# A change to a kernel

A Trainium2 kernel in raw Bass. Each change is traced through the code before it is run; then its result is given, and at the end why.

## The inputs

The reference program's inputs, by name, type and shape:

~~~text
x: float32 [8, 256, 256]
condB_tauraws: float32 [8]
cond_256: float32 [8, 64]
condB_bn2: float32 [8]
cond_1024: float32 [8, 256]
itok_B_0_2: int32 [8]
itok_B_0_6: int32 [8]
itok_B_0_63: int32 [8]
L0_cond_tau_ctx: float32 []
L0_cond_Wg: float32 [256, 512]
L0_cond_bg: float32 [256]
L0_cond_Wn1: float32 [64, 256]
L0_cond_bn1: float32 [64]
L0_cond_Wsoma: float32 [256, 256]
L0_cond_bsoma: float32 [256]
L0_cond_Wtemp: float32 [256, 256]
L0_cond_btemp: float32 [256]
L0_cond_Wout: float32 [256, 256]
L0_cond_gamma: float32 [256]
L0_cond_beta: float32 [256]
L0_attn_in_proj_w: float32 [256, 1056]
L0_attn_conv_k: float32 [4, 1, 1056]
L0_attn_conv_b: float32 [1056]
L0_attn_theta: float32 [1, 1, 32, 16, 1]
L0_attn_decay_slopes: float32 [28]
L0_attn_anchor_slopes: float32 [4]
L0_attn_score_scale: float32 [32]
L0_attn_deriv_logits: float32 [3]
L0_attn_W_re: float32 [16, 16]
L0_attn_W_im: float32 [16, 16]
L0_attn_norm_scale: float32 [32]
L0_attn_out_proj_w: float32 [512, 256]
L0_cond2_W1: float32 [256, 64]
L0_cond2_b1: float32 [64]
L0_cond2_v: float32 [64]
L0_ffn_gate_w: float32 [256, 8]
L0_ffn_ew1: float32 [8, 256, 512]
L0_ffn_ew2: float32 [8, 256, 512]
L0_ffn_ew3: float32 [8, 512, 256]
L0_ffn_sw1: float32 [256, 512]
L0_ffn_sw2: float32 [256, 512]
L0_ffn_sw3: float32 [512, 256]
L1_cond_down_w: float32 [8, 256, 128]
L1_cond_down_b: float32 [8, 128]
L1_cond_up_w: float32 [8, 128, 256]
L1_cond_up_b: float32 [8, 256]
L1_cond_ln_g: float32 [8, 256]
L1_cond_ln_b: float32 [8, 256]
L1_attn_wq: float32 [256, 256]
L1_attn_wk: float32 [256, 256]
L1_attn_wv: float32 [256, 256]
L1_attn_wo: float32 [256, 256]
L1_attn_gq: float32 [256]
L1_attn_gk: float32 [256]
L1_attn_gv: float32 [256]
L1_attn_go: float32 [256]
L1_cond2_W: float32 [64, 256, 256]
L1_cond2_b: float32 [64, 256]
L1_ffn_weight: float32 [256, 256]
L1_ffn_bias: float32 [256]
~~~

## The kernel

This version passes the check below. Parts that the changes do not touch are left out, as marked.

~~~python
from contextlib import ExitStack
import concourse.bass as bass
import numpy as np
from concourse import mybir
F32 = mybir.dt.float32
BF16 = mybir.dt.bfloat16
F16 = mybir.dt.float16
I32 = mybir.dt.int32
ACT = mybir.ActivationFunctionType
ALU = mybir.AluOpType
AX = mybir.AxisListType
P = 128
B, S, D = 8, 256, 256
# ... lines 14 to 16 left out
NS = T // P
DC = D // P
# ... lines 19 to 24 left out
TAPS = 4
# ... lines 26 to 31 left out
NH, HD = 16, 16
# ... lines 33 to 38 left out
VEC_COLS = [("tau", 1 + ND), ("deriv", 3), ("bg", DC), ("btemp", DC), ("bsoma", DC), ("gamma", DC), ("beta", DC),
            ("bn1", 1), ("bn2", 1), ("blend", DC * ND), ("conv_k", TAPS * 9), ("conv_b", 9), ("theta", IC),
            ("slope", 1), ("score_scale", 1), ("norm_re", 1), ("norm_im", 1), ("b1", 1), ("fbias", DC),
            ("eps5", 1), ("eps6", 1), ("half_pi", 1), ("zero", 1)]
# ... lines 43 to 48 left out
WEIGHTS = {
    "w_g": (P, (2 * DC, D)), "w_n1": (P, (DC, HID)), "w_n2": (HID, (ND,)), "w_soma": (P, (DC, D)),
    "w_temp": (P, (DC, D)), "w_out": (P, (DC, D)), "w_in": (P, (DC, C_IN)), "w_re": (P, (P,)), "w_im": (P, (P,)),
    "w_proj": (P, (IC, D)), "w_1": (P, (DC, HID)), "v_col": (HID, (1,)), "w_route": (P, (DC, NE)),
}
CONSTS = {
    "ident": (P, (P,)), "ones": (P, (1,)), "head_sum": (P, (IC, HEADS_B)),
    "pool_count": (P, (3, 2)), "dist": (HEADS_B, (S,)), "head_sel": (HEADS_B, (IC, P)),
    "causal": (P, (P,)), "expert_no": (P, (NS, NE)),
}
EARLY = ["ident", "ones", "w_n1", "w_soma", "w_g", "w_n2", "dist", "w_temp", "w_out"]
MID = ["w_in", "head_sel", "head_sum", "w_re", "w_im", "w_proj", "w_1", "v_col", "pool_count", "w_route",
       "expert_no"]
N_EARLY, N_MID = len(EARLY) + 1, len(MID) + 1
DVE_MAXIMA, DVE_SLOPES, DVE_SUMS = 4, 23, 44
SLOT_STEPS, ORDER_STEPS = 20, 24
CHAIN = {"dve_1": 326, "act_1": 64, "dve_3": 220, "act_3": 98}
PAIRS = TILES // 2
class Signal:
    def __init__(self, sem, per_tile, before):
        self.sem, self.per_tile, self.before, self.given = sem, per_tile, before, 0
    def at(self, t, k, u=None):
        if u is None:
            return t * self.per_tile + (self.before + k)
        return t * (2 * self.per_tile) + (self.before + 2 * (k - 1) + u + 1)
def adaln_attention_ffn(nc, dram, out):
    with ExitStack() as ctx:
        def sb(name, shape, dt=F32):
            return ctx.enter_context(nc.sbuf_tensor(name, shape, dt))
        signals = []
        def signal(name, per_tile=1, before=0):
            signals.append((name, Signal(ctx.enter_context(nc.semaphore(name)), per_tile, before)))
            return signals[-1][1]
        def further(last, n, per_tile):
            signals.append((signals[0][0], Signal(last.sem, per_tile, last.before + n * last.per_tile)))
# ... lines 84 to 86 left out
        def col(name, k=0, p=P):
            at = VEC[name][0] + k
            return vecs[0:p, at:at + 1]
        expert_w = sb("expert_w", [P, EXPERTS, 2 * DC * FF + FC * D])
# ... lines 91 to 93 left out
        def down_weight(m, c):
            at = 2 * DC * FF + m * D + c * P
# ... lines 96 to 109 left out
        tern_vo = sb("tern_vo", [P, 2, DC, D], BF16)
        w_scale = sb("w_scale", [P, 8])
        qk_scale = sb("qk_scale", [P, 1])
        f8_w = sb("f8_w", [P, DC, D], BF16)
# ... lines 114 to 124 left out
        EXPERT = 2 * DC * FF + FC * D
        arena_b = spare[:, 5 * EXPERT:5 * EXPERT + UNITS * T]
        class Stream:
            def __init__(self, u, arena):
# ... lines 129 to 132 left out
                def rows(a, n=2):
                    return unit(a, n).rearrange("p (s d) -> p s d", s=NS)
                self.unit, self.chunk, self.rows = unit, chunks, rows
# ... lines 136 to 140 left out
                self.scaled = [chunks(6, 2), chunks(8, 2)]
# ... lines 142 to 144 left out
                self.temporal, self.cond_rows = chunks(2, 2), rows(4)
# ... lines 146 to 157 left out
                self.x1_rows, self.pooled, self.pooled_rows = rows(9), chunks(20, 2), rows(11)
                self.picked = [rows(5), rows(7)] if u else \
                    [spare[:, 13 * 1024 + k * 1024:][:, 0:1024].rearrange("p (s d) -> p s d", s=NS) for k in (0, 1)]
                self.bottle, self.adapt_y = unit(2), rows(3)
                self.attn_in, self.scaled_in = rows(5), rows(7)
                self.int_rows = unit(9).bitcast(BF16).rearrange("p (s d) -> p s d", s=NS)
                self.int_tt = unit(10).bitcast(BF16).rearrange("p (c n) -> p c n", c=DC)
                self.q_t, self.k_t, self.v_rows = chunks(11, 4), chunks(15, 4), rows(19)
# ... lines 166 to 169 left out
                self.head_out, self.yscale_b = rows(9), unit(3)
                self.y_rows = unit(11).bitcast(BF16).rearrange("p (s d) -> p s d", s=NS)
# ... lines 172 to 186 left out
            def sm(self, at, n, p=P):
                return self.small[0:p, at:at + n]
# ... lines 189 to 198 left out
        streams = [Stream(0, arena_a), Stream(1, arena_b)]
        A = streams[0]
        sm = A.sm
# ... lines 202 to 207 left out
        zeros = spare[:, 5 * EXPERT + UNITS * T:5 * EXPERT + UNITS * T + D]
        pooled_in, x1_in = [A.chunk(0, 2), A.chunk(2, 2)], [A.chunk(4, 2), A.chunk(6, 2)]
        rows_in = [A.rows(8), A.rows(10)]
# ... lines 211 to 218 left out
        rows_dram = nc.dram_tensor("rows_scratch", (TILES, P, NS, D), F32).ap()
        slot_in_dram = nc.dram_tensor("slot_in_scratch", (SLOTS, P, D), F32).ap()
        slot_out_dram = nc.dram_tensor("slot_out_scratch", (SLOTS, P, D), F32).ap()
# ... lines 222 to 234 left out
        dve_chain_1 = signal("dve_chain_1", CHAIN["dve_1"])
        act_chain_1 = signal("act_chain_1", CHAIN["act_1"])
# ... lines 237 to 337 left out
        pe_picked_t = signal("pe_picked_t")
        x2_whole = signal("x2_whole")
        dve_chain_3 = further(dve_chain_1, PAIRS, CHAIN["dve_3"])
        act_chain_3 = further(act_chain_1, PAIRS, CHAIN["act_3"])
        NG = 12 * BT
        pe_bottle = signal("pe_bottle")
        bottle_ready = signal("bottle_ready")
        pe_adapt = signal("pe_adapt")
        adapt_stats = further(cond_stats, TILES, 1)
# ... lines 347 to 352 stand in the diff
        pe_scale = signal("pe_scale", 2)
        diag_ready = signal("diag_ready", 2)
        scale_ready = signal("scale_ready", 2)
        pe_q = signal("pe_q")
        q_ready = signal("q_ready")
        pe_k = signal("pe_k")
        k_ready = signal("k_ready")
        pe_v = signal("pe_v")
        v_ready = signal("v_ready")
# ... lines 362 to 377 left out
        class Group:
            def __init__(self, n):
# ... lines 380 to 384 left out
                self.first, self.last = k in (0, 4), k in (3, 11)
# ... lines 386 to 393 left out
        def _(sp):
            def load(name, dst, sig):
                sp.dma_start(dst, dram[name]).then_inc(sig.sem, 16)
            def fetch(dst, src, t, sig):
                sp.dma_start(dst, src[bass.ds(t, 1)].rearrange("a p c n -> (a p) c n")).then_inc(sig.sem, 16)
            def keep(dst, t, src, sig):
                sp.dma_start(dst[bass.ds(t, 1)].rearrange("a p c n -> (a p) c n"), src).then_inc(sig.sem, 16)
# ... lines 401 to 414 left out
            sp.dma_start(slot_in_dram.rearrange("n p d -> p n d"),
                         zeros[:, None, :].broadcast_to([P, SLOTS, D])).then_inc(slots_zeroed.sem, 16)
# ... lines 417 to 460 left out
            with sp.Fori(0, PAIRS) as t:
                for u in (0, 1):
# ... lines 463 to 467 left out
                    for b in range(BT):
                        if b:
                            who = sp.value_load(ids_row[0:1, bass.ds(first + b, 1)])
                        def own(dst, name, pattern, to=None):
                            src = dram[name][bass.ds(who, 1)].rearrange(pattern)
                            sp.dma_start(dst, src if to is None else src.broadcast_to(to)).then_inc(own_in[u].sem, 16)
# ... lines 474 to 477 left out
                        own(s.adapt_rows[:, 0, b, :], "ln_g", "a b d -> (a b) d", [P, D])
                        own(s.adapt_rows[:, 1, b, :], "ln_b", "a b d -> (a b) d", [P, D])
# ... lines 480 to 488 left out
        def _(pool):
# ... lines 490 to 508 left out
            for t in range(TILES):
# ... lines 510 to 514 left out
                for c in range(2):
                    for k in range(NS):
                        at = bass.IndirectOffsetOnAxis(ap=slots[:, c, t * NS + k:t * NS + k + 1], axis=0)
                        nc.gpsimd.indirect_dma_start(streams[u].picked[c][:, k, :], None, slot_out_rows, at,
                                                     bounds_check=SLOTS * P - 1).then_inc(gathered[u].sem, 16)
        @block.scalar
        def _(act):
# ... lines 522 to 528 left out
            setup(a(sm(0, 1, HEADS_B), col("slope", 0, HEADS_B), ACT.Abs))
            setup(a(sm(1, 1, HEADS_B), sm(0, 1, HEADS_B), ACT.Exp, scale=-1.0))
# ... lines 531 to 534 left out
            setup(a(time_w[:, :], time_w[:, :], ACT.Exp, scale=slope[:, 0:1]))
            chain = act_chain_1
            def step(t, ins, sig=None):
                sig = sig or chain
                sig.given += 1
                ins.then_inc(sig.sem, 1)
                act.wait_ge(sig.sem, t * period(sig) + (sig.before + sig.given))
            def condition(t):
                for u, s in enumerate(streams):
                    act.wait_ge(pe_soma.sem, pe_soma.at(t, 1, u))
                    step(t, a(s.h1, s.bank(0, p=HID), ACT.Gelu, bias=col("bn1", 0, HID)), h1_ready)
                    step(t, a(s.soma[:, 0, :], s.bank(1), ACT.Gelu, bias=col("bsoma", 0)))
                    step(t, a(s.soma[:, 1, :], s.bank(2), ACT.Gelu, bias=col("bsoma", 1)), soma_ready)
                for u, s in enumerate(streams):
                    act.wait_ge(pe_gate.sem, pe_gate.at(t, 1, u))
                    step(t, a(s.gate_t[:, 0, :], s.bank(3), ACT.Tanh, bias=half_b[:, 0:1], scale=0.5))
                    step(t, a(s.gate_t[:, 1, :], s.bank(0), ACT.Tanh, bias=half_b[:, 1:2], scale=0.5), gate_tanh)
                for u, s in enumerate(streams):
                    act.wait_ge(pe_mod.sem, pe_mod.at(t, 1, u))
                    step(t, a(s.mod, s.bank(1, p=ND), ACT.Tanh, bias=half_b[0:ND, 4:5], scale=0.5), mod_tanh)
# ... lines 555 to 557 left out
                for u, s in enumerate(streams):
                    act.wait_ge(pe_temp.sem, pe_temp.at(t, 1, u))
                    step(t, a(s.gate_t[:, 0, :], s.bank(2), ACT.Tanh, bias=half_b[:, 2:3], scale=0.5))
                    step(t, a(s.gate_t[:, 1, :], s.bank(3), ACT.Tanh, bias=half_b[:, 3:4], scale=0.5), temp_tanh)
                for u, s in enumerate(streams):
                    act.wait_ge(cond_stats.sem, cond_stats.at(t, 1, u))
                    step(t, a(s.sm(0, NS), s.stat_var, ACT.Sqrt, bias=col("eps5"), scale=0.25), cond_std)
                for u, s in enumerate(streams):
                    act.wait_ge(pe_cond_t.sem, pe_cond_t.at(t, 1, u))
                    step(t, a(s.cond[:, 0, :], s.bank(2), ACT.Identity, bias=col("beta", 0), scale=col("gamma", 0)))
                    step(t, a(s.cond[:, 1, :], s.bank(3), ACT.Identity, bias=col("beta", 1), scale=col("gamma", 1)),
                         cond_ready)
            def z_out(t, s, bank, which, chunk, copied, p=P):
                step(t, a(s.conv[which][0:p, :], s.bank(bank, p=p), ACT.Identity,
                          bias=col("conv_b", chunk, p), scale=col("conv_k", TAPS * chunk + TAPS - 1, p)))
                step(t, a(s.zpad[0:p, which, :, TAPS - 1:], s.bank(bank, p=p).rearrange("p (b n) -> p b n", b=BT),
                          ACT.Copy), copied)
            def scan_attention(t):
# ... lines 576 to 587 left out
                for c in range(IC):
                    for u, s in enumerate(streams):
                        act.wait_ge(val_ready.sem, val_ready.at(t, c + 1, u))
                        step(t, a(s.turns, s.conv[0], ACT.Identity, bias=col("zero"), scale=theta_turns[:, c:c + 1]))
                        step(t, a(s.phi, s.conv[0], ACT.Identity, bias=col("zero"), scale=col("theta", c)), phi_ready)
                    for u, s in enumerate(streams):
                        act.wait_ge(gconv_ready.sem, gconv_ready.at(t, c + 1, u))
                        step(t, a(s.gtanh, s.conv[1], ACT.Tanh, scale=0.5), gtanh_ready)
                    for u, s in enumerate(streams):
                        act.wait_ge(angle_ready.sem, angle_ready.at(t, c + 1, u))
                        step(t, a(s.turns, s.conv[0], ACT.Identity, bias=deriv[:, 1:2], scale=deriv[:, 3:4]), linear_ready)
                    for u, s in enumerate(streams):
# ... lines 600 to 603 left out
                        step(t, a(s.cos_t, s.angle, ACT.Sin, bias=col("half_pi"), scale=-1.0), trig_ready)
# ... lines 605 to 614 left out
                for u, s in enumerate(streams):
                    act.wait_ge(pe_sq.sem, pe_sq.at(t, IC, u))
                    step(t, a(s.rms_b, s.bank(3, p=HEADS_B), ACT.Sqrt, bias=col("eps5", 0, HEADS_B)), rms_sqrt)
            def pool_prompt(t):
                for u, s in enumerate(streams):
# ... lines 620 to 622 left out
                    step(t, a(s.score_h, s.bank(0, p=HID), ACT.Tanh, bias=col("b1", 0, HID)), score_hid)
                for u, s in enumerate(streams):
                    act.wait_ge(score_max.sem, score_max.at(t, 1, u))
                    for g in range(4):
                        step(t, a(s.pool_w[:, g, :], s.masked[:, g, :], ACT.Exp, bias=s.sm(8 + g, 1),
# ... lines 628 to 640 left out
            def shared_expert(t):
                for n in range(2 * FC):
                    act.wait_ge(pe_up.sem, pe_up.at(t, n + 1))
                    step(t, a(act_h[n % 2], psum[:, 3 + n % 2, :], ACT.Tanh, scale=0.5), h_tanh)
            def slot_tanh_of(i, k):
                q = k % 2
                act.wait_ge(pe_slot_h.sem, pe_slot_h.at(i, k + 1))
                a(slot_h[q], psum[:, q, :], ACT.Tanh, scale=0.5).then_inc(slot_tanh.sem, 1)
            def slot_out_of(i, k):
                q = k % 2
                act.wait_ge(pe_slot_g_t.sem, pe_slot_g_t.at(i, k + 1))
                a(slot_g_t[q], psum[:, 4, :].rearrange("p (c n) -> p c n", c=FC), ACT.Copy).then_inc(slot_g_t_ready.sem, 1)
                act.wait_ge(pe_slot_out.sem, pe_slot_out.at(i, k + 1))
                act.wait_ge(slot_stored[q].sem, slot_stored[q].at(i, 0))
                a(slot_out[:, q, :], psum[:, 6, 0:D], ACT.Copy).then_inc(slot_out_ready.sem, 1)
# ... lines 656 to 670 stand in the diff
                step(t, a(s.sm(204, NS), s.sm(200, NS), ACT.Sqrt, bias=col("eps6"), scale=1.0 / D), done)
            def attention(t):
                for u, s in enumerate(streams):
# ... lines 674 to 679 stand in the diff
                    for u, s in enumerate(streams):
                        if g == 0:
                            act.wait_ge(pe_q.sem, pe_q.at(t, 1, u))
                            step(t, a(s.q_t, s.bank(0, 4), ACT.Copy), q_ready)
                        if g == 1:
                            act.wait_ge(pe_scale.sem, pe_scale.at(t, 1, u))
                            step(t, a(s.kscale_b, s.bank(2), ACT.Copy), scale_ready)
                def probs_out(n, u, s):
                    g = group(n)
                    act.wait_ge(row_max.sem, row_max.at(t, n + 1, u))
                    if n >= 2:
                        act.wait_ge(pe_probs_t.sem, pe_probs_t.at(t, n - 1, u))
                    for j, head in enumerate(g.heads):
                        cols = slice(j * g.width, (j + 1) * g.width)
                        step(t, a(s.probs[n % 2][:, cols], s.bank(n % 2)[:, cols], ACT.Exp,
                                  bias=s.sm(320 + g.s * NH + head, 1), scale=s.sm(216 + g.s, 1),
                                  accum_out=s.sm(384 + g.s * NH + head, 1)), probs_ready if j == len(g.heads) - 1 else None)
                for n in range(NG + 1):
                    if n < NG:
                        for u, s in enumerate(streams):
                            probs_out(n, u, s)
                    if n and group(n - 1).last:
                        for u, s in enumerate(streams):
                            act.wait_ge(pe_heads.sem, pe_heads.at(t, n, u))
                            step(t, a(s.heads_t, s.bank(3), ACT.Copy), heads_t_ready)
                for u, s in enumerate(streams):
# ... lines 706 to 711 stand in the diff
                    step(t, a(s.yscale_b, s.bank(2), ACT.Copy), scale_ready)
            def last_ffn(t):
                for u, s in enumerate(streams):
                    act.wait_ge(pe_f8.sem, pe_f8.at(t, 1, u))
                    step(t, a(s.half_t, s.bank(2, 2), ACT.Copy), half_ready)
            with act.Fori(0, PAIRS) as t:
                condition(t)
                scan_attention(t)
                pool_prompt(t)
            with act.Fori(0, PAIRS) as t:
                shared_expert(t)
            slot_tanh_of(0, 0)
            with act.Fori(0, SLOT_PAIRS - 1) as i:
                for k in (1, 2):
                    slot_tanh_of(i, k)
                    slot_out_of(i, k - 1)
            slot_tanh_of(SLOT_PAIRS - 1, 1)
            slot_out_of(SLOT_PAIRS - 1, 0)
# ... lines 730 to 736 stand in the diff
        def _(dve):
            v = nc.vector
            def setup(ins):
                setup_dve.given += 1
                ins.then_inc(setup_dve.sem, 1)
                dve.wait_ge(setup_dve.sem, setup_dve.given)
            def round_to_even(dst, src):
                return v.tensor_scalar(dst, src, MAGIC, MAGIC, ALU.add, ALU.subtract)
            dve.wait_ge(loads["early"].sem, 16 * N_EARLY)
# ... lines 746 to 748 left out
            setup(v.tensor_tensor(blend[:, :, :], raw_blend, sm(20, DC)[:, :, None].broadcast_to([P, DC, ND]), ALU.subtract))
# ... lines 750 to 755 left out
            setup(v.tensor_scalar(half_b[0:ND, 2 * DC:2 * DC + 1], col("bn2", 0, ND), 0.5, None, ALU.mult))
# ... lines 757 to 768 left out
            setup(v.tensor_scalar(r, col("slope", 0, HEADS_B), 0.0, None, ALU.max))
# ... lines 770 to 776 left out
            setup(v.tensor_tensor(blend[:, :, :], blend[:, :, :], sm(20, DC)[:, :, None].broadcast_to([P, DC, ND]),
# ... lines 778 to 784 left out
            setup(v.tensor_scalar(w["w_re"][:, :], w["w_re"][:, :], col("norm_re"), 0.5, ALU.mult, ALU.mult))
            setup(v.tensor_scalar(w["w_im"][:, :], w["w_im"][:, :], col("norm_im"), 0.5, ALU.mult, ALU.mult))
# ... lines 787 to 795 left out
            setup(v.tensor_copy(causal_a[:, :].rearrange("p (k n) -> p k n", k=4),
                                w["causal"][:, None, :].broadcast_to([P, 4, P])))
# ... lines 798 to 801 left out
            setup(v.tensor_scalar(w_scale[:, 0:4], psum[:, 0, 0:4], 1.0 / (D * D), 1e-5, ALU.mult, ALU.max))
# ... lines 803 to 815 left out
            def float8_values(run, val, tmp, dst):
# ... lines 817 to 820 left out
                run(v.tensor_tensor(dst, val, tmp, ALU.subtract))
            float8_values(setup, raw_f8, f8_tmp, f8_w[:, :, :].rearrange("p c d -> p (c d)"))
            chain = dve_chain_1
            def step(t, ins, sig=None, wait=True):
                sig = sig or chain
                sig.given += 1
                ins.then_inc(sig.sem, 1)
                at = (sig.sem, t * period(sig) + (sig.before + sig.given))
                if wait:
                    dve.wait_ge(*at)
                return at
            def averages(t, dst, src, decay_col, last):
                for c in range(DC):
                    for b in range(BT):
                        tokens = slice(b * S, (b + 1) * S)
                        end = (c, b) == (DC - 1, BT - 1)
                        step(t, v.tensor_tensor_scan(dst[:, c, tokens], decay_col.broadcast_to([P, S]), src[:, c, tokens],
                                                     0.0, ALU.mult, ALU.add), last if end else None, wait=end)
            def row_stats(t, s, rows, last):
                for k in range(NS):
                    step(t, v.bn_stats(s.sm(32 + 6 * k, 6), rows[:, k, :]), wait=k == NS - 1)
                step(t, v.memset(s.sm(620, 1), 0.0), wait=False)
                for k in range(NS):
                    end = k == NS - 1
                    step(t, v.bn_aggr(s.sm(24 + 2 * k, 2), s.sm(32 + 6 * k, 6)), last if end else None, wait=end)
            def condition(t):
# ... lines 847 to 855 left out
                for d in range(ND):
                    for u, s in enumerate(streams):
                        dve.wait_ge(pe_mod_rows.sem, pe_mod_rows.at(t, d + 1, u))
                        for c in range(DC):
                            step(t, v.scalar_tensor_tensor(s.scaled[d % 2][:, c, :], s.gated[:, c, :], blend[:, c, d:d + 1],
# ... lines 861 to 863 left out
                        averages(t, s.trace[d % 2], s.scaled[d % 2], decay[:, 1 + d:2 + d], trace_ready)
# ... lines 865 to 878 left out
            def tap(t, s, which, chunk, p, j, last):
                acc = s.conv[which][0:p, :].rearrange("p (b n) -> p b n", b=BT)
                return step(t, v.scalar_tensor_tensor(acc, s.zpad[0:p, which, :, j:j + S],
                                                      col("conv_k", TAPS * chunk + j, p), acc, ALU.mult, ALU.add),
                            last if j == TAPS - 2 else None, wait=False)
            def scan_attention(t):
# ... lines 885 to 893 left out
                for u, s in enumerate(streams):
                    raw = s.conv[0][0:HEADS_B, :]
                    dve.wait_ge(*done[u])
                    done[u] = step(t, v.tensor_scalar(raw, raw, col("score_scale", 0, HEADS_B), 20.0, ALU.mult, ALU.min),
# ... lines 898 to 902 left out
                for u, s in enumerate(streams):
                    dve.wait_ge(p_exp.sem, p_exp.at(t, 1, u))
                    by_batch = s.p_t.rearrange("p (b n) -> p b n", b=BT)
                    step(t, v.tensor_tensor(by_batch, by_batch, time_w[:, None, :].broadcast_to([HEADS_B, BT, S]), ALU.mult))
                    for b in range(BT):
                        tokens = slice(b * S, (b + 1) * S)
                        step(t, v.tensor_tensor_scan(s.inv_den[:, tokens], one[0:HEADS_B, :].broadcast_to([HEADS_B, S]),
# ... lines 910 to 912 left out
                def convolutions(c):
                    for u, s in enumerate(streams):
                        done = [None, None]
                        dve.wait_ge(val_copied.sem, val_copied.at(t, c + 1, u))
                        for j in range(TAPS - 1):
                            for which, chunk, last in ((0, c, val_ready), (1, IC + c, gconv_ready)):
# ... lines 919 to 922 left out
                                done[which] = tap(t, s, which, chunk, P, j, last)
                convolutions(0)
                for c in range(IC):
                    done = [None, None]
                    for u, s in enumerate(streams):
                        dve.wait_ge(phi_ready.sem, phi_ready.at(t, c + 1, u))
                        done[u] = step(t, round_to_even(s.turns, s.turns), wait=False)
# ... lines 930 to 948 left out
                    for u, s in enumerate(streams):
# ... lines 950 to 954 left out
                        for mean, part, at in ((s.mean_re, s.cos_t, weighed[0]), (s.mean_im, s.sin_t, weighed[1])):
                            dve.wait_ge(*at)
                            for b in range(BT):
                                tokens = slice(b * S, (b + 1) * S)
                                at = step(t, v.tensor_tensor_scan(mean[:, tokens], one.broadcast_to([P, S]), part[:, tokens],
# ... lines 960 to 979 left out
            def pool_prompt(t):
# ... lines 981 to 990 left out
                for u, s in enumerate(streams):
                    dve.wait_ge(pe_score.sem, pe_score.at(t, 1, u))
                    for b in range(BT):
                        dst = s.masked[:, 2 * b:2 * b + 2, :]
                        for k in range(3):
                            src = s.bank(1)[:, b * S:(b + 1) * S][:, None, :].broadcast_to([P, 2, S]) if k == 0 else dst
                            step(t, v.scalar_tensor_tensor(dst, pool_mask[:, k, :, :], s.sm(600 + 3 * b + k, 1), src,
# ... lines 998 to 1006 left out
            def route(t):
                number = w["expert_no"][:, :, :]
                top1, top2, which, e2, w1, w2 = 164, 168, 172, 160, 176, 180
                for u, s in enumerate(streams):
                    def cols(at):
                        return s.sm(at, NS * NE).rearrange("p (s e) -> p s e", s=NS)
                    def wide(at):
                        return s.sm(at, NS)[:, :, None].broadcast_to([P, NS, NE])
# ... lines 1015 to 1017 left out
                    for top, onehot in ((top1, first), (top2, second)):
                        step(t, v.tensor_reduce(out=s.sm(top, NS), in_=score, axis=AX.X, op=ALU.max))
                        step(t, v.tensor_tensor(tmp, score, wide(top), ALU.is_lt))
# ... lines 1021 to 1023 left out
                        if top == top1:
# ... lines 1025 to 1036 left out
            def order():
# ... lines 1038 to 1050 left out
                one = w["ones"][:, 0:1].broadcast_to([P, N])
# ... lines 1052 to 1054 left out
                sort(round_to_even(blocks, blocks))
# ... lines 1056 to 1062 left out
                sort(v.tensor_tensor(cols(run), cols(run), shift[:, :, None].broadcast_to([P, NE, BLOCKS]), ALU.add))
# ... lines 1064 to 1070 left out
                sort(v.tensor_tensor(ended, slot_block,
                                     end[0:1, None, 0:NE - 1].broadcast_to([1, SLOTS, NE - 1]), ALU.is_ge))
# ... lines 1073 to 1088 left out
            def slot_gate(i, k):
                q = k % 2
                dve.wait_ge(slot_tanh.sem, slot_tanh.at(i, k + 1))
                v.scalar_tensor_tensor(slot_h[q], slot_h[q], 1.0, psum[:, q, :], ALU.add, ALU.mult) \
                    .then_inc(slot_h_ready.sem, 1)
                dve.wait_ge(slot_h_ready.sem, slot_h_ready.at(i, k + 1))
                dve.wait_ge(pe_slot_u.sem, pe_slot_u.at(i, k + 1))
                v.scalar_tensor_tensor(slot_g[q], slot_h[q], 0.5, psum[:, 2 + q, :], ALU.mult, ALU.mult) \
                    .then_inc(slot_g_ready.sem, 1)
            def slot_tokens(i, k):
# ... lines 1099 to 1109 stand in the diff
                            row, share, end = s.picked[0][:, k, :], s.sm(608 + NS * c + k, 1), k == NS - 1
                            if c == 0:
                                step(t, v.tensor_scalar(row, row, share, None, ALU.mult), wait=end)
                            else:
                                step(t, v.scalar_tensor_tensor(row, s.picked[1][:, k, :], share, row, ALU.mult, ALU.add),
                                     picked_sum if end else None, wait=end)
# ... lines 1116 to 1126 stand in the diff
                        step(t, v.tensor_scalar(s.attn_in[:, k, :], s.token_banks(1)[:, k, :], s.stat[:, k, 0:1],
                                                s.sm(4 + k, 1), ALU.subtract, ALU.mult), wait=k == NS - 1)
                    dve.wait_ge(own_in[u].sem, own_in[u].at(t, 8 * BT * 16))
                    for k, op in ((0, ALU.mult), (1, ALU.add)):
                        for b in range(BT):
# ... lines 1132 to 1138 stand in the diff
                step(t, v.tensor_reduce(out=top, in_=s.scaled_in, axis=AX.X, op=ALU.max, apply_absolute_value=True))
# ... lines 1140 to 1148 stand in the diff
                    step(t, v.tensor_scalar(s.row_diag[:, k, :], w["ident"][:, :], s.sm(at + k, 1), None, ALU.mult),
                         last if end else None, wait=end)
            def attention(t):
                dve.wait_ge(g_rows_in.sem, 16)
                for g in range(3):
                    for u, s in enumerate(streams):
# ... lines 1155 to 1163 stand in the diff
                        if g == 1:
# ... lines 1165 to 1170 stand in the diff
                    dve.wait_ge(out_stored[u].sem, out_stored[u].at(t, 0))
                    step(t, v.tensor_tensor(s.k_t, s.bank(0, 4), s.kscale_b[:, None, :].broadcast_to([P, 4, T]), ALU.mult),
                         k_ready)
                for u, s in enumerate(streams):
                    dve.wait_ge(pe_v.sem, pe_v.at(t, 1, u))
                    for k in range(NS):
                        end = k == NS - 1
                        step(t, v.tensor_scalar(s.v_rows[:, k, :], s.token_banks(2)[:, k, :], s.sm(232 + k, 1), None,
                                                ALU.mult), v_ready if end else None, wait=end)
# ... lines 1180 to 1194 left out
                def quotients(n, u, s):
                    g = group(n)
                    if g.last:
# ... lines 1198 to 1200 left out
                        for odd in (0, 1):
                            two = s.bank(2).rearrange("p (g x) -> p g x", g=NH // 2)[:, :, odd * 48:odd * 48 + HD]
                            out = s.head_out[:, g.s, :].rearrange("p (g o d) -> p g o d", g=NH // 2, o=2)[:, :, odd, :]
                            share = sums[:, odd:NH:2][:, :, None].broadcast_to([P, NH // 2, HD])
# ... lines 1205 to 1208 left out
                    for u, s in enumerate(streams):
                        if n + 1 < NG:
                            maxima(n + 1, u, s)
                        if n >= 2:
                            quotients(n - 2, u, s)
                    for u, s in enumerate(streams):
                        probs_t_out(n, u, s)
                for u, s in enumerate(streams):
                    quotients(NG - 1, u, s)
# ... lines 1218 to 1226 stand in the diff
                    step(t, v.tensor_tensor(s.f8_a[:, 0, :], s.bank(3), s.yscale_b, ALU.mult), wait=False)
                    step(t, v.tensor_tensor(s.f8_a[:, 1, :], s.bank(0), s.yscale_b, ALU.mult))
                    step(t, v.tensor_tensor(s.x, s.x, s.f8_a, ALU.add), x3_ready)
            def last_ffn(t):
                for u, s in enumerate(streams):
                    dve.wait_ge(pe_cat.sem, pe_cat.at(t, 1, u))
                    for c in range(DC):
                        for b in range(BT):
                            tokens = slice(b * S, (b + 1) * S)
# ... lines 1236 to 1242 left out
                for u, s in enumerate(streams):
                    dve.wait_ge(half_ready.sem, half_ready.at(t, 1, u))
                    for c in range(DC):
                        end = c == DC - 1
                        step(t, v.scalar_tensor_tensor(s.out_t[:, c, :], s.half_t[:, c, :], col("fbias", c), s.x[:, c, :],
# ... lines 1248 to 1254 left out
            with dve.Fori(0, PAIRS) as t:
                shared_expert(t)
            slot_tokens(0, 0)
            slot_gate(0, 0)
            slot_tokens(0, 1)
            with dve.Fori(0, SLOT_PAIRS - 1) as i:
                for k in (1, 2):
                    slot_gate(i, k)
                    slot_tokens(i, k + 1)
# ... lines 1264 to 1271 stand in the diff
        def _(pe):
            mm = nc.tensor.matmul
            def add_up(dst, pairs):
                for k, (lhs, rhs) in enumerate(pairs):
                    ins = mm(dst, lhs, rhs, start=k == 0, stop=k == len(pairs) - 1)
                return ins
            dve_sums = setup_dve
            pe.wait_ge(dve_sums.sem, DVE_SUMS)
            pe.wait_ge(loads["early"].sem, 16 * N_EARLY)
            mm(psum[:, 0, 0:4], w["ones"][:, 0:1].broadcast_to([P, P]), sm(44, 4), start=True, stop=True).then_inc(setup_pe.sem, 1)
            pe.wait_ge(setup_dve.sem, DVE_SUMS + 1)
            def condition(t):
# ... lines 1284 to 1301 left out
                def mod_rows(s, d):
                    mm(s.bank(2 + d % 2), w["ident"][0:ND, d:d + 1].broadcast_to([ND, P]), s.mod,
# ... lines 1304 to 1384 left out
            def pool_prompt(t):
# ... lines 1386 to 1394 left out
                for u, s in enumerate(streams):
                    pe.wait_ge(score_hid.sem, score_hid.at(t, 1, u))
                    mm(s.bank(1), w["v_col"][:, 0:1].broadcast_to([HID, P]), s.score_h, start=True, stop=True) \
# ... lines 1398 to 1427 left out
            def order():
# ... lines 1429 to 1431 left out
                for bank, what in ((0, earlier), (1, w["ones"][:, 0:1].broadcast_to([P, P]))):
# ... lines 1433 to 1470 left out
            def slot_down(i, k):
                expert = pe.value_load(slot_expert[0:1, bass.ds(i * 2 + k, 1)])
                pe.wait_ge(slot_out_ready.sem, slot_out_ready.at(i, k))
                pe.wait_ge(slot_g_t_ready.sem, slot_g_t_ready.at(i, k + 1))
                add_up(psum[:, 6, 0:D],
                       [(slot_g_t[k % 2][:, m, :], routed_weight(expert, 2 * DC * FF + m * D, D)) for m in range(FC)]) \
                    .then_inc(pe_slot_out.sem, 1)
            def slot_step(i, k, last=False):
                slot_up(i, k, 0, pe_slot_h)
                slot_turn_g(i, k - 1)
                slot_up(i, k, 1, pe_slot_u)
# ... lines 1482 to 1489 stand in the diff
                        for k in range(NS):
# ... lines 1491 to 1505 stand in the diff
                        dst = s.token_banks(1)[:, k, :]
                        for c in range(DC):
                            mm(dst[:, c * P:(c + 1) * P], s.x[:, c, tokens], w["ident"][:, :], start=c == 0, stop=False,
                               skip_group_check=True)
                        mm(dst, w["ones"][0:1, 0:1].broadcast_to([1, P]), s.adapt_bu[:, k // 2, :], start=False, stop=False,
                           skip_group_check=True)
                        ins = mm(dst, s.bottle[:, tokens], s.adapt_up[:, k // 2, :], start=False, stop=True,
                                 skip_group_check=True)
                    ins.then_inc(pe_adapt.sem, 1)
            def integers_t(s, rows):
                for c in range(DC):
                    for k in range(NS):
                        ins = nc.tensor.transpose(s.bank_b(c, 1)[:, 0, k * P:(k + 1) * P], rows[:, k, c * P:(c + 1) * P],
                                                  ident_b[:, :])
                return ins
            def attention(t):
                for g in range(3):
                    for u, s in enumerate(streams):
                        pe.wait_ge(int_ready.sem, int_ready.at(t, g + 1, u))
# ... lines 1525 to 1528 left out
                        integers_t(s, s.int_rows).then_inc(pe_int_t.sem, 1)
                        if g == 1:
                            pe.wait_ge(diag_ready.sem, diag_ready.at(t, 1, u))
                            mm(s.bank(2), w["ones"][:, 0:1].broadcast_to([P, P]), s.row_diag.rearrange("p s q -> p (s q)"),
# ... lines 1533 to 1564 left out
                def transposed(n, u, s):
# ... lines 1566 to 1568 left out
                    if n >= 2 and group(n - 2).last:
# ... lines 1570 to 1587 left out
                def heads_rows(n, u, s):
                    g = group(n)
                    if g.last:
# ... lines 1591 to 1612 left out
                for u, s in enumerate(streams):
                    pe.wait_ge(int_ready.sem, int_ready.at(t, 4, u))
                    integers_t(s, s.y_rows).then_inc(pe_int_t.sem, 1)
                    pe.wait_ge(diag_ready.sem, diag_ready.at(t, 2, u))
                    mm(s.bank(2), w["ones"][:, 0:1].broadcast_to([P, P]), s.row_diag.rearrange("p s q -> p (s q)"),
# ... lines 1618 to 1646 left out
            pe.wait_ge(sort_dve.sem, ORDER_STEPS)
            pe.wait_ge(x2_ready.sem, x2_ready.at(PAIRS, 0))
            slot_turn(0, 0)
            slot_up(0, 0, 0, pe_slot_h)
            slot_up(0, 0, 1, pe_slot_u)
            slot_turn(0, 1)
            with pe.Fori(0, SLOT_PAIRS - 1) as i:
                for k in (1, 2):
                    slot_step(i, k)
            slot_step(SLOT_PAIRS - 1, 1, last=True)
# ... lines 1657 to 1664 stand in the diff
            per = period(s)
            if s.given and per and per != s.given: print("BAD", name, per, s.given)
def setup_arrays(inputs):
    f = {n: np.asarray(a) for n, a in inputs.items()}
    def rows(a, k):
        return a.reshape(k, P, -1).transpose(1, 0, 2)
    def lhs(a, k):
        return rows(a.T, k)
    vecs = np.zeros((P, NVEC), np.float32)
    def put(name, a):
        at, n = VEC[name]
# ... lines 1676 to 1679 left out
    put("tau", np.broadcast_to(np.concatenate([f["L0_cond_tau_ctx"].reshape(1), f["condB_tauraws"]]), (P, 1 + ND)))
    put("deriv", np.broadcast_to(f["L0_attn_deriv_logits"], (P, 3)))
# ... lines 1682 to 1699 left out
    for name, value in (("eps5", 1e-5), ("eps6", 1e-6), ("half_pi", np.pi / 2), ("zero", 0.0)):
# ... lines 1701 to 1707 left out
    a = {
# ... lines 1709 to 1711 left out
        "w_out": lhs(f["L0_cond_Wout"], DC), "w_in": rows(f["L0_attn_in_proj_w"], DC),
        "w_re": block_diagonal(f["L0_attn_W_re"]), "w_im": block_diagonal(f["L0_attn_W_im"]),
        "w_proj": rows(f["L0_attn_out_proj_w"], IC), "w_1": rows(f["L0_cond2_W1"], DC),
        "v_col": f["L0_cond2_v"].reshape(HID, 1),
        "w_route": rows(f["L0_ffn_gate_w"], DC),
        "qkvo": np.stack([lhs(f["L1_attn_" + n], DC) for n in ("wq", "wk", "wv", "wo")], 1),
        "w_f8": lhs(f["L1_ffn_weight"], DC),
        "g_rows": np.broadcast_to(np.stack([f["L1_attn_" + n] for n in ("gq", "gk", "gv", "go")]), (P, 4, D)),
        "ids_row": np.concatenate([f["itok_B_0_6"], f["itok_B_0_63"]]).reshape(1, 2 * B),
        "kind_ids": np.broadcast_to(f["itok_B_0_2"], (P, B)),
        "down_w": f["L1_cond_down_w"].reshape(8, DC, P, P).transpose(0, 2, 1, 3),
        "down_b": f["L1_cond_down_b"].reshape(8, P, 1),
        "up_w": f["L1_cond_up_w"], "up_b": f["L1_cond_up_b"].reshape(8, 1, D),
        "ln_g": f["L1_cond_ln_g"].reshape(8, 1, D), "ln_b": f["L1_cond_ln_b"].reshape(8, 1, D),
        "cat_w": f["L1_cond2_W"].reshape(64, DC, P, D).transpose(0, 2, 1, 3),
# ... lines 1727 to 1732 left out
    down = down.reshape(EXPERTS, FC, P, D).transpose(0, 2, 1, 3).reshape(EXPERTS, P, -1)
# ... lines 1734 to 1750 left out
    a["slot_block"] = np.broadcast_to(np.arange(SLOTS, dtype=np.float32)[:, None], (SLOTS, NE - 1))[None]
    a["expert_no"] = np.broadcast_to(np.arange(NE, dtype=np.float32), (P, NS, NE))
    return {n: np.ascontiguousarray(v) for n, v in a.items()}
def kernel(**inputs):
# ... lines 1755 to 1764 left out
    return y.transpose(0, 3, 2, 1).reshape(B, S, D)
~~~

## The check

Each version is built for the chip and then run in the instruction-level simulator with its race detector on. The run must end, and the outputs must be finite and agree with the reference within bounds. A version can fail by a data race, a semaphore race, a deadlock, NaN or inf, wrong values, a read of memory that it has not written, or a refusal by the build. The simulator fills memory that was never written with NaN and refuses most reads of bytes that still belong to an earlier tile.

## Change 1, to the kernel above

~~~diff
--- before.py
+++ after.py
@@ -347,6 +347,8 @@
         adapt_std = further(cond_std, TILES, 1)
         adapt_ready = signal("adapt_ready")
         rms_in = signal("rms_in", 2)
+        amax_ready = signal("amax_ready", 4)
+        scaled_ready = signal("scaled_ready", 4)
         int_ready = signal("int_ready", 4)
         pe_int_t = signal("pe_int_t", 4)
         int_t = signal("int_t", 4)
@@ -656,15 +658,21 @@
                 act.wait_ge(slot_out_ready.sem, slot_out_ready.at(i, k + 1))
                 act.dma_start(slot_out_dram[bass.ds(i * 2 + k, 1)].rearrange("a p d -> (a p) d"), slot_out[:, q, :]) \
                     .then_inc(slot_stored[q].sem, 16)
-            def adapter(t):
-                for u, s in enumerate(streams):
+            def adapter(t, us):
+                for u, s in us:
                     act.wait_ge(pe_bottle.sem, pe_bottle.at(t, 1, u))
                     for b in range(BT):
                         step(t, a(s.bottle[:, b * S:(b + 1) * S], s.bank(0)[:, b * S:(b + 1) * S], ACT.Relu,
                                   bias=s.adapt_bd[:, b:b + 1]), bottle_ready if b else None)
-                for u, s in enumerate(streams):
+                for u, s in us:
                     act.wait_ge(adapt_stats.sem, adapt_stats.at(t, 1, u))
                     step(t, a(s.sm(0, NS), s.stat_var, ACT.Sqrt, bias=col("eps5")), adapt_std)
+            def scaled(t, u, s, g):
+                act.wait_ge(amax_ready.sem, amax_ready.at(t, g + 1, u))
+                for k in range(NS):
+                    ins = a(s.scaled_in[:, k, :], s.scaled_in[:, k, :], ACT.Identity, bias=col("zero"), scale=s.sm(212 + k, 1))
+                    if k == NS - 1:
+                        step(t, ins, scaled_ready)
             def mean_square(t, s, rows, scratch, done):
                 for k in range(NS):
                     step(t, a(scratch[:, k, :], rows[:, k, :], ACT.Square, accum_out=s.sm(200 + k, 1)))
@@ -674,6 +682,8 @@
                     act.wait_ge(adapt_ready.sem, adapt_ready.at(t, 1, u))
                     mean_square(t, s, s.attn_in, s.adapt_y, rms_in)
                 for g in range(3):
+                    for u, s in enumerate(streams):
+                        scaled(t, u, s, g)
                     for u, s in enumerate(streams):
                         act.wait_ge(pe_int_t.sem, pe_int_t.at(t, g + 1, u))
                         step(t, a(s.int_tt, s.bank_b(0, 2), ACT.Copy), int_t)
@@ -706,6 +716,8 @@
                     act.wait_ge(heads_ready.sem, heads_ready.at(t, 2 * BT, u))
                     mean_square(t, s, s.head_out, s.scaled_in, rms_in)
                 for u, s in enumerate(streams):
+                    scaled(t, u, s, 3)
+                for u, s in enumerate(streams):
                     act.wait_ge(pe_int_t.sem, pe_int_t.at(t, 4, u))
                     step(t, a(s.y_tt, s.bank_b(0, 2), ACT.Copy), int_t)
                     act.wait_ge(pe_scale.sem, pe_scale.at(t, 2, u))
@@ -730,7 +742,8 @@
             slot_out_of(SLOT_PAIRS - 1, 1)
             chain = act_chain_3
             with act.Fori(0, PAIRS) as t:
-                adapter(t)
+                for us in ([(0, streams[0])], [(1, streams[1])]):
+                    adapter(t, us)
                 attention(t)
                 last_ffn(t)
         @block.vector
@@ -1099,11 +1112,11 @@
                 dve.wait_ge(pe_slot_t.sem, pe_slot_t.at(i, k + 1))
                 v.tensor_copy(slot_t[:, k % 2, :, :], psum[:, 5, 0:D].rearrange("p (c n) -> p c n", c=DC)) \
                     .then_inc(slot_t_ready.sem, 1)
-            def picked(t):
-                for u, s in enumerate(streams):
+            def picked(t, us):
+                for u, s in us:
                     at = bass.ds((t * 2 + u) * NS, NS)
                     step(t, v.tensor_copy(s.sm(608, 2 * NS).rearrange("p (c s) -> p c s", c=2), shares[:, :, at]))
-                for u, s in enumerate(streams):
+                for u, s in us:
                     dve.wait_ge(gathered[u].sem, gathered[u].at(t, 2 * NS * 16))
                     for c in range(2):
                         for k in range(NS):
@@ -1116,11 +1129,11 @@
                     dve.wait_ge(pe_picked_t.sem, pe_picked_t.at(t, 1, u))
                     dve.wait_ge(x2_in[u].sem, x2_in[u].at(t, 16))
                     step(t, v.tensor_tensor(s.x, s.x, s.bank(0, 2), ALU.add), x2_whole)
-            def adapter(t):
-                for u, s in enumerate(streams):
+            def adapter(t, us):
+                for u, s in us:
                     dve.wait_ge(pe_adapt.sem, pe_adapt.at(t, 1, u))
                     row_stats(t, s, s.token_banks(1), adapt_stats)
-                for u, s in enumerate(streams):
+                for u, s in us:
                     dve.wait_ge(adapt_std.sem, adapt_std.at(t, 1, u))
                     step(t, v.reciprocal(s.sm(4, NS), s.sm(0, NS)))
                     for k in range(NS):
@@ -1132,7 +1145,7 @@
                             mine = s.attn_in[:, 2 * b:2 * b + 2, :]
                             row = s.adapt_rows[:, k, b, :][:, None, :].broadcast_to([P, 2, D])
                             step(t, v.tensor_tensor(mine, mine, row, op), adapt_ready if (b, k) == (1, 1) else None)
-            def to_integers(t, s, rows, g, dst, scale_at, last):
+            def token_scales(t, s, rows, g, scale_at):
                 row = g_rows[:, g, :][:, None, :].broadcast_to([P, NS, D])
                 step(t, v.tensor_tensor(s.scaled_in, rows, row, ALU.mult))
                 top, scale, r = s.sm(212, NS), s.sm(scale_at, NS), s.sm(208, NS)
@@ -1140,9 +1153,10 @@
                 step(t, v.tensor_tensor(top, top, r, ALU.mult))
                 step(t, v.tensor_scalar(scale, top, 1e-5, 1.0 / 127, ALU.max, ALU.mult))
                 step(t, v.reciprocal(top, scale))
-                step(t, v.tensor_tensor(top, top, r, ALU.mult))
-                step(t, v.tensor_tensor(s.scaled_in, s.scaled_in, top[:, :, None].broadcast_to([P, NS, D]), ALU.mult))
-                step(t, round_to_even(dst, s.scaled_in), last)
+                step(t, v.tensor_tensor(top, top, r, ALU.mult), amax_ready)
+            def to_integers(t, u, s, g, dst):
+                dve.wait_ge(scaled_ready.sem, scaled_ready.at(t, g + 1, u))
+                step(t, round_to_even(dst, s.scaled_in), int_ready)
             def diagonals(t, s, at, last):
                 for k in range(NS):
                     end = k == NS - 1
@@ -1155,9 +1169,7 @@
                         if g == 0:
                             dve.wait_ge(rms_in.sem, rms_in.at(t, 1, u))
                             step(t, v.reciprocal(s.sm(208, NS), s.sm(204, NS)))
-                        else:
-                            dve.wait_ge(pe_int_t.sem, pe_int_t.at(t, g, u))
-                        to_integers(t, s, s.attn_in, g, s.int_rows, 224 + 4 * g, int_ready)
+                        token_scales(t, s, s.attn_in, g, 224 + 4 * g)
                         if g == 0:
                             step(t, v.tensor_scalar(s.sm(216, NS), s.sm(224, NS), qk_scale[:, 0:1], None, ALU.mult))
                             step(t, v.tensor_scalar(s.sm(220, NS), s.sm(216, NS), -1.0, None, ALU.mult))
@@ -1165,6 +1177,10 @@
                             diagonals(t, s, 228, diag_ready)
                         if g == 2:
                             step(t, v.tensor_scalar(s.sm(232, NS), s.sm(232, NS), w_scale[:, 2:3], None, ALU.mult))
+                    for u, s in enumerate(streams):
+                        if g:
+                            dve.wait_ge(pe_int_t.sem, pe_int_t.at(t, g, u))
+                        to_integers(t, u, s, g, s.int_rows)
                 for u, s in enumerate(streams):
                     dve.wait_ge(pe_k.sem, pe_k.at(t, 1, u))
                     dve.wait_ge(scale_ready.sem, scale_ready.at(t, 1, u))
@@ -1218,9 +1234,11 @@
                 for u, s in enumerate(streams):
                     dve.wait_ge(rms_in.sem, rms_in.at(t, 2, u))
                     step(t, v.reciprocal(s.sm(208, NS), s.sm(204, NS)))
-                    to_integers(t, s, s.head_out, 3, s.y_rows, 236, int_ready)
+                    token_scales(t, s, s.head_out, 3, 236)
                     step(t, v.tensor_scalar(s.sm(236, NS), s.sm(236, NS), w_scale[:, 3:4], None, ALU.mult))
                     diagonals(t, s, 236, diag_ready)
+                for u, s in enumerate(streams):
+                    to_integers(t, u, s, 3, s.y_rows)
                 for u, s in enumerate(streams):
                     dve.wait_ge(scale_ready.sem, scale_ready.at(t, 2, u))
                     dve.wait_ge(pe_o.sem, pe_o.at(t, 1, u))
@@ -1264,8 +1282,9 @@
             slot_gate(SLOT_PAIRS - 1, 1)
             chain = dve_chain_3
             with dve.Fori(0, PAIRS) as t:
-                picked(t)
-                adapter(t)
+                for us in ([(0, streams[0])], [(1, streams[1])]):
+                    picked(t, us)
+                    adapter(t, us)
                 attention(t)
                 last_ffn(t)
         @block.tensor
@@ -1482,8 +1501,8 @@
                 if not last:
                     slot_turn(i, k + 1)
                 slot_down(i, k - 1)
-            def picked(t):
-                for u, s in enumerate(streams):
+            def picked(t, us):
+                for u, s in us:
                     pe.wait_ge(out_ready.sem, out_ready.at(t, 0, u))
                     pe.wait_ge(picked_sum.sem, picked_sum.at(t, 1, u))
                     for c in range(DC):
@@ -1491,15 +1510,15 @@
                             ins = nc.tensor.transpose(s.bank(c)[:, k * P:(k + 1) * P],
                                                       s.picked[0][:, k, c * P:(c + 1) * P], w["ident"][:, :])
                     ins.then_inc(pe_picked_t.sem, 1)
-            def adapter(t):
-                for u, s in enumerate(streams):
+            def adapter(t, us):
+                for u, s in us:
                     pe.wait_ge(x2_whole.sem, x2_whole.at(t, 1, u))
                     pe.wait_ge(own_in[u].sem, own_in[u].at(t, 8 * BT * 16))
                     for b in range(BT):
                         tokens = slice(b * S, (b + 1) * S)
                         ins = add_up(s.bank(0)[:, tokens], [(s.adapt_down[:, b, c, :], s.x[:, c, tokens]) for c in range(DC)])
                     ins.then_inc(pe_bottle.sem, 1)
-                for u, s in enumerate(streams):
+                for u, s in us:
                     pe.wait_ge(bottle_ready.sem, bottle_ready.at(t, 1, u))
                     for k in range(NS):
                         tokens = slice(k * P, (k + 1) * P)
@@ -1657,8 +1676,9 @@
             slot_turn_g(SLOT_PAIRS - 1, 1)
             slot_down(SLOT_PAIRS - 1, 1)
             with pe.Fori(0, PAIRS) as t:
-                picked(t)
-                adapter(t)
+                for us in ([(0, streams[0])], [(1, streams[1])]):
+                    picked(t, us)
+                    adapter(t, us)
                 attention(t)
                 last_ffn(t)
         for name, s in signals:
~~~

### Trace

1. The diff, hunk by hunk.
 - Two new signals, `amax_ready` and `scaled_ready`, each with `per_tile` 4.
 - Scalar `adapter(t, us)` takes a list of streams. The new `scaled(t, u, s, g)` multiplies `scaled_in` in place by `sm(212 + k)`.
 - Scalar `attention` calls `scaled` for both streams before each of the three `int_tt` copies, and again with g=3 before `y_tt`.
 - The scalar loop, and `picked` and `adapter` on the vector and tensor engines, now run stream 0 and then stream 1.
 - Vector `to_integers` is split. `token_scales` ends on `amax_ready`; the new `to_integers` waits on `scaled_ready`, rounds, and gives `int_ready`. The vector multiply of `scaled_in` by `top` is gone.
 - Vector `attention` runs `token_scales` for both streams, then `to_integers` for both, with the `pe_int_t` wait moved to the second loop.
 - The line `CHAIN = {"dve_1": 326, "act_1": 64, "dve_3": 220, "act_3": 98}` is in no hunk.

2. New signal numbers. `at(t, k, u)` gives `t*8 + 2*(k-1) + u + 1`. For `amax_ready` the producer order is g=0 u0, g=0 u1, g=1 u0 and so on, so the values in trip 0 are 1 to 8. The scalar wait with k=g+1 asks for 1, 2, 3 … 8, and in trip 1 for 9 to 16. `scaled_ready` goes the same way: `scaled` makes one counted step per call, eight per trip. The waits match the producers.

3. Could the scalar multiply race on `scaled_in`? Four activations are issued and only the k=3 one goes through `step`. The Trainium skill's PSUM page states that the ScalarE queue is strict FIFO, and its tensor-engine page says that ACT does not reorder, so the last increment follows the earlier rows. Each row is read and written by its own instruction, and rows are disjoint. The vector rewrite at g+1 (`scaled_in, rows, row`) comes after `to_integers` for g, which waited on `scaled_ready` and then on its own `int_ready`. That ordering closes it.

4. Could `top` at `sm(212)` be overwritten while the scalar engine reads it? The next reduce into it is `token_scales` for g+1 of the same stream, again after the `scaled_ready` wait. For g=3, `mean_square` uses `scaled_in` as scratch, and the vector engine waits for `rms_in` before it writes there. No overlap is left.

5. Could `int_rows` be rewritten before the transposes have read it? `if g: dve.wait_ge(pe_int_t.sem, pe_int_t.at(t, g, u))` now stands directly before the rounding. The removed wait guarded only that destination, so it moved with its write.

6. Could the new order block within a trip? At g=1 the scalar engine runs `scaled` for both streams, then waits for `pe_int_t` and `pe_scale`. `diag_ready` is given inside the vector loop over `token_scales`, ahead of the rounding. The tensor engine waits for `int_ready` and then `diag_ready`. No cycle appears. In the adapter, stream 0 runs from `picked_sum` through `pe_picked_t`, `x2_whole`, `pe_bottle`, `bottle_ready`, `pe_adapt`, `adapt_stats` and `adapt_std` in the same order on all three engines, then stream 1 does. Signal values still come in the order u0, u1.

7. Chain counts. `step` without a signal increments `chain`, and waits for `t * period(sig) + (sig.before + sig.given)`. Scalar: `adapter` makes the same calls as before, and `scaled` adds none to `chain`, so `act_3` keeps its 98.

8. Vector chain, old `to_integers`: multiply, reduce, `top*r`, scale, reciprocal, `top*r`, multiply by `top`. That is seven chain steps, with the rounding on `int_ready`. New: multiply, reduce, `top*r`, scale, reciprocal. That is five, since the second `top*r` now goes to `amax_ready` and the multiply is removed. Two fewer per call, four calls per stream, two streams: 16 fewer per trip.

9. Does anything else in the diff add 16 back? `picked` and `adapter` keep all their steps: per stream 1+7 and 8+1+4+3 chain steps. The moved waits increment nothing. `diagonals`, the `sm(216)`, `sm(220)`, `sm(232)` and `sm(236)` steps are unchanged. So the count per trip falls by exactly 16, whatever the unprinted lines contribute.

10. Was 220 the true count before? Printed old steps per stream: `picked` 8, `adapter` 16, the three-g part 1+21+2+3+1=28, `v_rows` 3, the output part 1+7+1+3=12, the two `f8_a` steps 2, the end of `last_ffn` 1. The sum is 70, or 140 for both. The maxima, quotients and middle of `last_ffn` are left out, so the other 80 cannot be checked line by line. The earlier version passes with this constant, and the final test `per != s.given` prints "BAD" for a mismatch. Too large a constant would have hung trip 1. Too small a one would have let trip-1 waits pass early. Hence 220 stands, and the new count is 204.

11. The effect of 204 against 220. The definition of `period` is left out; it must be known while instructions are emitted, before `given` is complete, and `dve_chain_3` is made with `CHAIN["dve_3"]`. `T` is `BT*S`=512, so `TILES` is 4 and `PAIRS` is 2; trips are t=0 and t=1.
 - Trip 0: the increments run from `before`+1 up to `before`+204, and each wait is met by its own increment.
 - Trip 1: the first chain step is the `shares` copy in `picked`. It raises the semaphore to `before`+205, and the vector engine then waits for `before`+220+1 = `before`+221.
 - That engine is the only producer of this chain and is itself blocked, so the remaining 16 increments cannot come.
 The tensor engine then stays at `picked_sum` for trip 1, and the scalar engine at `pe_bottle`. The final test only prints, so the build goes on.

12. Weighing. Data order around `scaled_in`, `sm(212)` and `int_rows` holds, and the new signals count correctly. The chain constant is the one thing left behind, and its hang is met on every schedule at the first vector chain wait of the second trip of the last loop. The remaining doubt is the unprinted `period`. The forecast is a hang.

Verdict before the run: it deadlocks (chance of passing: 8 in 100).

### Result

The version deadlocked.

~~~text
DeadlockException: Deadlock detected!
simulate(): machine quiescent with 22 timeline(s) still parked — deadlock:
  Core 0: DVE waits for an instruction of its own.
  The program has branches, so an instruction said to be still to come may never run.
  Core 0: DVE is stuck at I-7380 (FusedRegOps, just before kernel.py:1125): dve_chain_1
~~~

## Trying a fix

Steps 8 to 11 of the trace found this fault. The message's DVE stuck on `dve_chain_1` matches: `dve_chain_3` shares that semaphore, `"dve_3": 220` was left unchanged, and 16 fewer chain steps per trip leave 204, so the second trip waits for its own missing increments.

~~~diff
--- before.py
+++ after.py
@@ -63,5 +63,5 @@
 DVE_MAXIMA, DVE_SLOPES, DVE_SUMS = 4, 23, 44
 SLOT_STEPS, ORDER_STEPS = 20, 24
-CHAIN = {"dve_1": 326, "act_1": 64, "dve_3": 220, "act_3": 98}
+CHAIN = {"dve_1": 326, "act_1": 64, "dve_3": 204, "act_3": 98}
 PAIRS = TILES // 2
 class Signal:
~~~

With 204 as the period, the first chain wait of trip 1 asks for the count that its own increment gives, and `act_3` still counts 98. The new risk is a race that the hang hid: three of the four scaling activations carry no increment, and the reordered adapter may meet left-out waits. The last row's increment follows the earlier rows in the strict FIFO queue, so a pass is the likelier result. Chance of passing: 80 in 100.

The patched version passed the check.

The run confirms that 204 matches the steps given per trip, and in the simulator no race or wrong value lay behind the hang; it was not run on a chip. The patch cures the fault: each trip's chain waits again ask for counts that the engine itself supplies. It gives up nothing of the change and adds no order. The printed lines show no other period to mend, since `act_3` keeps its 98.

## Why change 1 failed

The rule that decides the case comes from the code. `step` waits for `t * period(sig) + (sig.before + sig.given)`, so the period must equal the counted steps given per trip. The end test only prints "BAD". Before the change the loop really made 220 such steps, and that agreement protected the waits. A chip would hang too, since no engine ever supplies the awaited count; not run.

The trace in hindsight. Steps 8 and 9 decided it, with the count per call and per trip; step 11 turned that into a wait that cannot be met. A recount of the printed steps agrees with step 10.

Step 10 rested on left-out vector lines and took the old constant as exact because the earlier kernel passes. Step 11 rested on the left-out `period` and on trip counts that come from the left-out `BT` and `TILES`. The results settle the doubt about `period`: the constant governs the wait. The patched version also shows no simulator fault in the `scaled_in`, `sm(212)` and `int_rows` ordering of steps 3 to 5.

To carry over. When a change adds or removes a counted step, or moves it to another signal, inside a loop whose waits use a fixed period per trip, recount the steps and compare them with that constant. Where the waiting engine is the only producer of the count, a constant that is too large lets trip 0 through and hangs the next trip. One that is too small lets the later trips' waits pass early, which can open a race.
